# A change to a kernel

A Trainium2 kernel in raw Bass. Each change is traced through the code before it is run; then its result is given, and at the end why.

## The inputs

From the reference program:

~~~python
kernel_name = 'mk_decoder_preln_d1_seqx_r8_3f6fa4'
~~~

The reference program's inputs, by name, type and shape:

~~~text
x: float32 [16, 256, 128]
ctx_1024: float32 [16, 64, 128]
L0_attn_Wq: float32 [128, 128]
L0_attn_Wk: float32 [128, 128]
L0_attn_Wv: float32 [128, 128]
L0_attn_Wo: float32 [128, 128]
L0_attn_gamma: float32 [128]
L0_attn_beta: float32 [128]
L0_xattn_Wk: float32 [128, 128]
L0_xattn_Wv: float32 [128, 128]
L0_xattn_bv: float32 [128]
L0_xattn_Wq: float32 [128, 128]
L0_xattn_bq: float32 [128]
L0_xattn_Wo: float32 [128, 128]
L0_xattn_bo: float32 [128]
L0_ffn_Wr: float32 [128, 8]
L0_ffn_br: float32 [8]
L0_ffn_W1: float32 [8, 128, 512]
L0_ffn_b1: float32 [8, 512]
L0_ffn_W2: float32 [8, 512, 128]
L0_ffn_b2: float32 [8, 128]
~~~

## The kernel

This version passes the check below. Parts that the changes do not touch are left out, as marked.

~~~python
import concourse.bass as bass
from concourse import mybir
from contextlib import ExitStack
F32 = mybir.dt.float32
F32R = mybir.dt.float32r
BF16 = mybir.dt.bfloat16
ALU = mybir.AluOpType
ACT = mybir.ActivationFunctionType
AX = mybir.AxisListType
P = 128
B, S, E = 16, 256, 128
C = 64
H, D = 16, 8
NE, F = 8, 512
FB = F // P
TOK = 2 * S
NT = TOK // P
NP = B * S // TOK
NG, NJ = 4, 4
ROWS = 4 * D
VW = 32
LN_EPS = 1e-5
K_SCALE = float(D) ** -0.5
C_SCALE = float(E) ** -0.5
MASKED = -1e30
BISECTIONS = 25
WIDTH = 1.0 - (1.0 / NE) ** 0.5
CHUNKS = NE * FB
DVE_BLOCKS = 11
RB = 3
HB = 3
EARLY = 4
LAG = 2
SLOTS = CHUNKS + LAG + 2
LN_Z = 1
Z_STEPS = [
# ... lines 37 to 43 left out
A_STEPS = [
# ... lines 45 to 52 left out
    (28, "XO", 0, "m"), (28.5, "NA", 2, "-"), (33, "T3", 0, "m"),
]
X_STEPS = [
    (0.5, "LG", 0, "m"), (35.5, "GT", 0, "-"),
]
G_STEPS = [
    (1.5, "GA", 0, "s"), (10.5, "GA", 1, "t"), (11, "GA", 2, "s"), (13, "GA", 3, "t"),
]
SUM_AT = 24
BISECT_FROM = 2
FIRST_Z = [
    (0, "NZ", 0, "-"), (0.5, "T1", 0, "m"), (2, "Q", 0, "s"), (3, "K", 0, "t"), (3, "V", 0, "m"),
    (4, "wo", 0, "u"), (4, "xwk", 0, "v"), (4.2, "xwv", 0, "y"), (4.4, "xwo", 0, "m"),
# ... lines 66 to 74 left out
FIRST_A = [
# ... lines 76 to 92 left out
FIRST_LN_Z = (0, 1)
TABLES = ("wo", "bo", "xwk", "xwv", "xwo", "bias", "cT", "kp", "vp", "ka", "kc", "vo")
W_ORDER = [s[1:3] for s in sorted(FIRST_Z, key=lambda s: s[0]) if s[1] in TABLES]
BUFFERS = "stmuvy"
NO_BUFFER = "-"
class Phase:
    KINDS = [("Z", "W"), ("A", "Z"), ("X", "A", "Z"), ("X", "A", "Z", "G"), ("X", "A", "G"), ("X", "G"), ("G",)]
    LOOP, ROUNDS = 3, NP - 3
    def __init__(self, kind, g=None, f=None, a=None, z=None):
        self.g, self.f, self.a, self.z = g, f, a, z
        self.parts = self.KINDS[kind]
        self.once = kind < 2
        self.ln_z = FIRST_LN_Z[kind] if kind < 2 else LN_Z
        self.before = {b: sum(self.count(k, b) * (self.ROUNDS if k == self.LOOP else 1) for k in range(kind))
                       for b in BUFFERS}
        if kind == self.LOOP:
            for b in BUFFERS:
                if self.count(kind, b):
                    self.before[b] = g * self.count(kind, b) + self.before[b]
        self.order = {b: [s[1:3] for s in self.all_steps(self.parts) if s[3] == b] for b in BUFFERS}
    @staticmethod
    def all_steps(parts):
        lists = {"X": X_STEPS, "A": A_STEPS, "Z": Z_STEPS, "G": G_STEPS}
        if "X" in parts or "G" in parts:
            steps = [s for p in "XAZG" if p in parts for s in lists[p]]
        else:
            steps = FIRST_A if "A" in parts else FIRST_Z
        return sorted(steps, key=lambda s: s[0])
    @classmethod
    def count(cls, kind, b):
        return sum(s[3] == b for s in cls.all_steps(cls.KINDS[kind]))
    def fill(self, step):
        return self.before[step[3]] + self.order[step[3]].index(step[1:3])
    def find(self, name, n=0):
        return next(s for s in self.all_steps(self.parts) if s[1:3] == (name, n))
    def steps(self, slot):
        return [s for s in self.all_steps(self.parts) if int(s[0]) == slot]
def run_phases(eng, body):
    body(Phase(0, z=0))
    body(Phase(1, a=0, z=1))
    body(Phase(2, f=0, a=1, z=2))
    with eng.Fori(0, Phase.ROUNDS) as i:
        body(Phase(3, g=i, f=i + 1, a=i + 2, z=i + 3))
    body(Phase(4, g=NP - 3, f=NP - 2, a=NP - 1))
    body(Phase(5, g=NP - 2, f=NP - 1))
    body(Phase(6, g=NP - 1))
def bass_decoder_layer(nc, x, ctx_in, wq, wk, wv, wo, gamma, beta, xwk, xwv, xbv, xwq, xbq, xwo, xbo,
                       wr, br, w1, b1, w2, b2, out):
    x_v = x.rearrange("b (t p) e -> p (b t) e", p=P)
    out_v = out.rearrange("b (t p) e -> p (b t) e", p=P)
    ctx_v = ctx_in.rearrange("(n b) c e -> (b c) n e", b=2)
    ctx = ExitStack()
    with ctx:
        def sb(name, shape, dt=F32):
            return ctx.enter_context(nc.sbuf_tensor(name, shape, dt))
        def ps(name, shape):
            return ctx.enter_context(nc.psum_tensor(name, shape, F32))
        def sem(name):
            return ctx.enter_context(nc.semaphore(name))
        ident = sb("ident", [P, P])
        ident_bf = sb("ident_bf", [P, P], BF16)
        causal = sb("causal", [P, NG, P], BF16)
        zeros = sb("zeros", [NJ, 1, TOK])
        ones_r = sb("ones_r", [2, P], F32R)
        wT_hi = sb("wT_hi", [P, 4, P], F32R)
        wT_lo = sb("wT_lo", [P, 4, P], F32R)
# ... lines 159 to 172 left out
        w2_lo = sb("w2_lo", [P, CHUNKS, E], F32R)
        ka_hi = sb("ka_hi", [P, NP * P], F32R)
        ka_lo = sb("ka_lo", [P, NP * P], F32R)
        kc = sb("kc", [2, NP * P], F32R)
        vo_hi = sb("vo_hi", [P, NP, E], F32R)
        vo_lo = sb("vo_lo", [P, NP, E], F32R)
        x_t = sb("x_t", [P, NT, E])
# ... lines 180 to 212 left out
        x2, acc = sums[:, 0], sums[:, 1]
# ... lines 214 to 225 left out
        kc_lo = cT_lo[0:1, :]
        lgt = sb("lgt", [P, NT, NE])
        lmax = sb("lmax", [P, NT])
        above = sb("above", [P, NT, NE])
        lshift = sb("lshift", [P, NT])
        part = sb("part", [P, NT, NE])
        part2 = sb("part2", [P, NT, NE])
        part4 = sb("part4", [P, NT, 4])
        part8 = sb("part8", [P, NT, 2])
        crec2 = sb("crec2", [P, NT])
        mass = sb("mass", [P, NT])
        shift = sb("shift", [P, NT])
        gate0 = lgt
        gate = sb("gate", [P, NT, NE])
        xs = sb("xs", [P, NT, NE])
# ... lines 241 to 256 left out
        mask_base = sem("mask_base")
        const_made = sem("const_made")
# ... lines 259 to 271 left out
        full = {b: sem(f"full_{b}") for b in BUFFERS}
# ... lines 273 to 281 left out
        pool_turn = sem("pool_turn")
# ... lines 283 to 288 left out
        hlo_made = sem("hlo_made")
        second_done = sem("second_done")
        y_free = sem("y_free")
        above_made = sem("above_made")
        acc_begun = sem("acc_begun")
        gate_turn = sem("gate_turn")
        stored = sem("stored")
        block = ctx.enter_context(nc.Block())
        def filled(eng, ph, step):
            eng.wait_ge(full[step[3]], ph.fill(step) + 1)
        def drained(eng, ph, name, n=0):
            step = ph.find(name, n)
            eng.wait_ge(free[step[3]], ph.fill(step) + 1)
        def words(ap):
            return ap.bitcast(F32)
        def pair_of_heads(n):
            return prob[:, n // 2 % 2, 2 * (n % 2):2 * (n % 2) + 2, :]
        def blocks(ap, first):
            b = ap.rearrange("p (c t) -> p c t", t=P)
            return b[:, 0:3:2, :] if first else b[:, 1, :]
        def as_w2(ap):
            return ap.rearrange("p n f -> p (n f)").rearrange("p (c d) -> p c d", d=E)
        SPLIT = {"T1": ("z", 0, 3), "Q": ("z", 1, 3), "K": ("z", 2, 3),
                 "TA": ("a", 0, 4), "T2": ("a", 1, 4), "PT": ("a", 2, 4), "T3": ("a", 3, 4)}
        SPLIT_BUF = {"T1": (tT_hi, tT_lo), "Q": (q_hi, q_lo), "K": (k_hi, k_lo), "TA": (tT_hi, tT_lo),
                     "T2": (tT_hi, tT_lo), "PT": (cpT_hi, cpT_lo), "T3": (fT_hi, fT_lo)}
        SPLIT_SCALE = {"K": K_SCALE}
        STACK_DMAS = 3 * NG
        SQUARE = {"wo": 3, "xwk": 4, "xwv": 5, "xwo": 6}
        def hi_wait(eng, ph, name):
            k, at, n = SPLIT[name]
            pair = ph.z if k == "z" else ph.a
            eng.wait_ge(hi_made[k], pair * n + at + 1)
        @block.sync
        def _(sp):
            def row(v):
                return v.rearrange("(a e) -> a e", a=1)
# ... lines 326 to 334 left out
            sp.dma_start(wr_in[:, :], wr).then_inc(w_loaded, 16)
            sp.dma_start(xbo_b[:, :], row(xbo).to_broadcast([P, E])).then_inc(w_loaded, 16)
            sp.dma_start(br_b[:, :], row(br).to_broadcast([P, NE])).then_inc(w_loaded, 16)
            sp.dma_start(c_in[:, :, :], ctx_v).then_inc(c_loaded, 16)
            sp.dma_start(stage[:, :, :], w1.rearrange("n d f -> d n f")).then_inc(w1_loaded, 16)
            sp.wait_ge(const_made, 8)
            def stack_rows(ph):
                drained(sp, ph, "K")
                for r, src in enumerate((qk[:, 0:4:2, :], qk[:, 1:3, :], qk[:, 0:4:3, :])):
                    for g in range(NG):
                        sp.dma_start(words(stacks[r:P:4, :, g, :]), words(src[g * 32:(g + 1) * 32, :, :]))\
                          .then_inc(stacked, 16)
            def nm_rows(ph, b):
                drained(sp, ph, "MT", b)
                t = slice(b * S, (b + 1) * S)
                for g in range(NG):
                    for r, src in enumerate((nm_hi, nm_lo)):
                        sp.dma_start(words(qs[3 + 4 * r:P:ROWS, g, t]), words(src[g * NJ:(g + 1) * NJ, t]))\
                          .then_inc(nm_stacked[b], 16)
            def step(ph, s):
                name, n = s[1:3]
                if name == "V":
                    stack_rows(ph)
                if name == "MT":
                    nm_rows(ph, n)
                if (name, n) == ("SC", 15):
                    filled(sp, ph, s)
                    for r in range(2):
                        sp.dma_start(words(qs[3 + 4 * r:P:ROWS, :, :]), zeros[:, :, :].to_broadcast([NJ, NG, TOK]))\
                          .then_inc(nm_cleared, 16)
                if (name, n) == ("GA", NE // 2 - 1):
                    drained(sp, ph, name, n)
                    sp.dma_start(out_v[:, bass.ts(ph.g, NT), :], acc).then_inc(stored, 16)
                if name == "kc":
                    drained(sp, ph, name, n)
                    sp.dma_start(words(kc[1:2, n * TOK:(n + 1) * TOK]), words(kc_lo)).then_inc(kc_placed, 16)
                if (name, n) == ("vo", 1):
                    sp.wait_ge(w1_hi_made, 4)
                    sp.wait_ge(w1_lo_made, 4)
                    sp.dma_start(as_w2(stage[:, :, :]), w2.rearrange("n (c p) d -> p (n c) d", p=P)).then_inc(w2_loaded, 16)
            def body(ph):
                if "Z" in ph.parts and ph.a is not None:
                    sp.wait_ge(normed["z"], ph.z)
                    sp.dma_start(x_t[:, :, :], x_v[:, bass.ts(ph.z, NT), :]).then_inc(x_loaded, 16)
                if "A" in ph.parts:
                    if ph.f is not None:
                        sp.wait_ge(free["m"], ph.before["m"])
                    sp.dma_start(x_r[:, :, :], x_v[:, bass.ts(ph.a, NT), :]).then_inc(xr_loaded, 16)
                for t in range(SLOTS):
                    for s in ph.steps(t):
                        step(ph, s)
            run_phases(sp, body)
            sp.wait_ge(nm_cleared, 32 * NP)
            sp.wait_ge(stored, 16 * NP + 16)
        @block.gpsimd
        def _(pool):
            pool.memset(ident[:, :], 0.0).then_inc(ident_made, 1)
            pool.wait_ge(ident_made, 1)
            pool.affine_select(out=ident[:, :], in_=ident[:, :], compare_op=ALU.not_equal, fill=1.0, base=0,
                               pattern=[[-1, P]], channel_multiplier=1).then_inc(ident_made, 1)
            pool.memset(eps_t[:, :], LN_EPS).then_inc(mask_base, 1)
            pool.memset(minus_half[:, :], -0.5).then_inc(mask_base, 1)
            pool.wait_ge(mask_base, 2)
            steps_done = [0]
            def mark(ins):
                steps_done[0] += 1
                ins.then_inc(pool_step, 1)
            def settle():
                pool.wait_ge(pool_step, steps_done[0])
            def masks():
                pool.memset(words(qs[:, :, :]), 0.0).then_inc(const_made, 1)
                pool.memset(words(ks[:, :, :]), 1.0).then_inc(const_made, 1)
                pool.memset(v_t[:, :, :, :], 0.0).then_inc(mask_base, 1)
                pool.memset(causal[:, :, :], 0.0).then_inc(mask_base, 1)
                pool.wait_ge(mask_base, 4)
                pool.memset(v_t[:, :, :, D:D + 1], 1.0).then_inc(const_made, 1)
                pool.tensor_copy(ident_bf[:, :], ident[:, :]).then_inc(const_made, 1)
                pool.affine_select(out=causal[:, :, :], in_=causal[:, :, :], compare_op=ALU.is_ge, fill=MASKED,
                                   base=0, pattern=[[0, NG], [-1, P]], channel_multiplier=1).then_inc(const_made, 1)
                pool.memset(cp[:, :, :], 0.0).then_inc(const_made, 1)
                pool.memset(zeros[:, :, :], 0.0).then_inc(const_made, 1)
                pool.memset(words(ones_r[:, :]), 1.0).then_inc(const_made, 1)
            def mask(ph, s):
                drained(pool, ph, "SC", s[2])
                pool.sem_inc(pool_turn, 1)
                v = pair_of_heads(s[2])[:, :, 0:2 * P]
                pool.affine_select(out=v, in_=v, compare_op=ALU.is_ge, fill=0.0, base=0,
                                   pattern=[[0, 2], [0, 2], [1, P]], channel_multiplier=-1).then_inc(prob_made, 1)
            def inverse_deviation(k, at):
                pool.wait_ge(var_made[k], at * NT + NT)
                pool.tensor_tensor(vareps[:, :], mv[:, :, 1], eps_t[:, :], ALU.add).then_inc(vareps_made[k], 1)
                pool.wait_ge(vareps_made[k], at + 1)
                pool.tensor_tensor(rstd[:, :], vareps[:, :], minus_half[:, :], ALU.pow).then_inc(rstd_made[k], 1)
            def bisect(it):
                width = WIDTH * 0.5 ** (it + 1)
                settle()
                mark(pool.tensor_scalar(part[:, :, :], above[:, :, :], width, 0.0, ALU.subtract, ALU.max))
                settle()
                mark(pool.tensor_tensor(part2[:, :, :], part[:, :, :], part[:, :, :], ALU.mult))
                settle()
                mark(pool.tensor_tensor(part4[:, :, :], part2[:, :, 0:4], part2[:, :, 4:8], ALU.add))
                settle()
                mark(pool.tensor_tensor(part8[:, :, :], part4[:, :, 0:2], part4[:, :, 2:4], ALU.add))
                settle()
                mark(pool.tensor_tensor(mass[:, :], part8[:, :, 0], part8[:, :, 1], ALU.add))
                settle()
                if it < BISECTIONS - 1:
                    mark(pool.tensor_scalar(shift[:, :], mass[:, :], 1.0, width, ALU.is_ge, ALU.mult))
                    settle()
                    mark(pool.tensor_tensor(above[:, :, :], above[:, :, :],
                                            shift[:, :].unsqueeze(2).to_broadcast([P, NT, NE]), ALU.subtract))
                else:
                    pool.sem_inc(gate_turn, 1)
            def step(ph, s):
                name, n = s[1:3]
                if name == "SC":
                    mask(ph, s)
                if (name, n) == ("BT", 3):
                    inverse_deviation("a", ph.a * 3)
                if name == "XR":
                    pool.wait_ge(xr_loaded, ph.a * 16 + 16)
                    pool.tensor_tensor(x_r[:, :, :], x_r[:, :, :], wob[:, :].unsqueeze(1).to_broadcast([P, NT, E]),
                                       ALU.add).then_inc(xr_biased, 1)
                if name == "WO":
                    inverse_deviation("a", ph.a * 3 + 1)
                    drained(pool, ph, "WO")
                    pool.tensor_tensor(x1b[:, :, :], x1[:, :, :], xbo_b[:, :].unsqueeze(1).to_broadcast([P, NT, E]),
                                       ALU.add).then_inc(x1b_made, 1)
                if name == "XO":
                    inverse_deviation("a", ph.a * 3 + 2)
            def body(ph):
                if "W" in ph.parts:
                    inverse_deviation("z", ph.z)
                    masks()
                    for q in range(4):
                        e = slice(2 * q, 2 * q + 2)
                        pool.wait_ge(w1_hi_made, q + 1)
                        pool.tensor_tensor(w1_lo[:, e, :], stage[:, e, :], w1_hi[:, e, :], ALU.subtract)\
                            .then_inc(w1_lo_made, 1)
                    for n in range(EARLY):
                        mask(ph, ph.find("SC", n))
                    return
                for t in range(SLOTS):
                    if "Z" in ph.parts and t == ph.ln_z:
                        inverse_deviation("z", ph.z)
                    if "X" in ph.parts:
                        if t == 1:
                            pool.wait_ge(above_made, ph.f + 1)
                            pool.sem_inc(pool_turn, 1)
                        if t == SUM_AT:
                            pool.wait_ge(stored, ph.f * 16 + 16)
                            pool.sem_inc(pool_turn, 1)
                            pool.tensor_copy(acc, x2).then_inc(acc_begun, 1)
                        if BISECT_FROM <= t < BISECT_FROM + BISECTIONS:
                            bisect(t - BISECT_FROM)
                    for s in ph.steps(t):
                        step(ph, s)
                    for q in range(4):
                        c = slice(8 * q, 8 * q + 8)
                        if ph.once and t == W2_AT[q]:
                            pool.wait_ge(w2_hi_made, q + 1)
                            pool.tensor_tensor(w2_lo[:, c, :], as_w2(stage[:, :, :])[:, c, :], w2_hi[:, c, :],
                                               ALU.subtract).then_inc(w2_lo_made, 1)
                settle()
                pool.sem_inc(pool_turn, 1)
                pool.sem_clear(pool_step)
                steps_done[0] = 0
            run_phases(pool, body)
        @block.tensor
        def _(pe):
            def three(out_ap, w_hi, w_lo, m_hi, m_lo, start=True, stop=True):
                pe.matmul(out_ap, w_hi, m_lo, start=start, stop=False)
                pe.matmul(out_ap, w_lo, m_hi, start=False, stop=False)
                return pe.matmul(out_ap, w_hi, m_hi, start=False, stop=stop)
# ... lines 509 to 514 left out
            def transposes(dst, src):
                for k in range(NT):
                    last = pe.transpose(dst[:, k * P:(k + 1) * P], src[:, k, :], ident[:, :])
                return last
            def project_rows(dst, t_hi, t_lo, w_hi, w_lo):
                for k in range(NT):
                    w = slice(k * P, (k + 1) * P)
                    last = three(dst[:, w], t_hi[:, w], t_lo[:, w], w_hi, w_lo)
                return last
            def max_scores(ph, n, dst):
                b, kind = divmod(n // 2, 3)
                tile = 2 * b + (kind > 0)
                if n == 0:
# ... lines 528 to 530 left out
                    else:
                        pe.wait_ge(const_made, 8)
                gs, width = (range(NG), P) if kind == 0 else (range(2 * kind - 2, 2 * kind), S)
                for at, g in enumerate(gs):
# ... lines 535 to 544 left out
            def scores(ph, n, dst):
                b, g = divmod(n // 2, NG)
                if n % 8 == 0:
                    pair = ph.z if n < EARLY else ph.a
                    pe.wait_ge(nm_stacked[b], pair * 128 + 128)
                for first in (True, False):
                    for j in range(2):
                        r = slice(ROWS * (2 * (n % 2) + j), ROWS * (2 * (n % 2) + j + 1))
                        k0, q0, w = (0, 0, S) if first else (P, P, P)
                        last = pe.matmul(blocks(dst[:, j, 0:3 * P], first), ks[r, g, b * S + k0:b * S + k0 + P],
                                         qs[r, g, b * S + q0:b * S + q0 + w], start=True, stop=True)
                return last
            def values(ph, n, dst):
                b, g = divmod(n, NG)
                pe.wait_ge(prob_made, ph.a * 16 + 2 * n + 2)
                for first in (True, False):
                    for j in range(NJ):
                        o = dst[VW * j:VW * (j + 1), :]
                        last = pe.matmul(o[:, 0:S] if first else o[:, P:S], v_t[:, 2 * b + (not first), g * NJ + j, :],
                                         blocks(prob[:, n % 2, j, :], first), start=first, stop=True,
                                         skip_group_check=not first)
                return last
            def step(ph, s):
# ... lines 568 to 628 left out
                        w = slice(k * P, (k + 1) * P)
                        last = three(dst[:, k * NE:(k + 1) * NE], fT_hi[:, w], fT_lo[:, w], wr_hi[:, :], wr_lo[:, :])
                if name == "GA":
                    pe.wait_ge(y_free, ph.g * NE + NE)
                    for e in range(2):
                        for k in range(NT):
                            w = slice(k * P, (k + 1) * P)
# ... lines 636 to 658 left out
                if name == "vo":
                    last = project_rows(dst, vp_hi, vp_lo, xT_hi["xwo"], xT_lo["xwo"])
                last.then_inc(full[buf], 1)
            def first_product(ph, c):
                e, fb = divmod(c, FB)
                if c == 0:
                    pe.wait_ge(free["m"], ph.before["m"])
                    for b in "uvy":
                        pe.wait_ge(free[b], ph.before[b])
                    pe.wait_ge(w1_lo_made, 4)
                    pe.wait_ge(w2_lo_made, 4)
# ... lines 670 to 675 left out
            def second_product(ph, c):
                e, fb = divmod(c, FB)
                pe.wait_ge(hlo_made, ph.f * CHUNKS + c + 1)
                if fb == 0 and e > 0:
                    pe.wait_ge(y_free, ph.f * NE + e)
                three(y_ps[:, :], w2_hi[:, c, :], w2_lo[:, c, :], h_hi[:, c % HB, :], h_lo[:, c % HB, :],
                      start=(fb == 0), stop=(fb == FB - 1)).then_inc(second_done, 1)
            def body(ph):
                for t in range(SLOTS):
                    if "X" in ph.parts and t < CHUNKS:
                        first_product(ph, t)
                    if "X" in ph.parts and 0 <= t - LAG < CHUNKS:
                        second_product(ph, t - LAG)
                    for s in ph.steps(t):
                        step(ph, s)
            run_phases(pe, body)
        @block.scalar
        def _(act):
# ... lines 694 to 698 left out
            def table(ph, s):
# ... lines 700 to 726 left out
                ins.then_inc(table_hi, 1)
            def step(ph, s):
                t, name, n, buf = s
                if (name, n) in W_ORDER:
                    table(ph, s)
                if name in SPLIT:
                    filled(act, ph, s)
                    if name == "Q" and ph.a is not None:
                        act.wait_ge(stacked, ph.z * 16 * STACK_DMAS)
                    act.activation(SPLIT_BUF[name][0][:, :], ps_of[buf], ACT.Copy,
                                   scale=SPLIT_SCALE.get(name, 1.0)).then_inc(hi_made[SPLIT[name][0]], 1)
                if name == "SC":
                    filled(act, ph, s)
                    if n >= 4:
                        filled(act, ph, ph.find("PV", n // 2 - 2))
                    act.activation(pair_of_heads(n), halves[buf][:, :, 0:3 * P], ACT.Exp).then_inc(free[buf], 1)
                if name == "PV":
                    filled(act, ph, s)
                    act.activation(attT[:, n // NG, n % NG, :], ps_of[buf][:, 0:S], ACT.Copy).then_inc(free[buf], 1)
                if name == "XS":
                    act.wait_ge(cmax_made, ph.a + 1)
                    for k in range(NT):
                        h0 = (k // 2) * C
                        last = act.activation(cp[:, k, h0:h0 + C], ps_of[buf][:, k * C:(k + 1) * C], ACT.Exp,
                                              bias=cmax[:, k:k + 1], accum_out=csum[:, k:k + 1])
                    last.then_inc(free[buf], 1)
# ... lines 753 to 763 left out
                    act.wait_ge(hr_made, ph.f * DVE_BLOCKS + c + 1)
                    act.activation(h_hi[:, c % HB, :], hr[:, c % RB, :], ACT.Copy).then_inc(h_free, 1)
            def evacuate_y(ph, e):
                if "G" in ph.parts and e % 2 == 0:
                    filled(act, ph, ph.find("GA", e // 2))
                act.wait_ge(second_done, ph.f * CHUNKS + FB * (e + 1))
                act.activation(y_sb[:, e, :], y_ps[:, :], ACT.Identity,
                               bias=biasT[:, CHUNKS + e:CHUNKS + e + 1]).then_inc(y_free, 1)
            def body(ph):
                for t in range(SLOTS):
                    if "X" in ph.parts and t < CHUNKS:
                        hidden(ph, t)
                    c = t - LAG
                    if "X" in ph.parts and 0 <= c < CHUNKS and c % FB == FB - 1:
                        evacuate_y(ph, c // FB)
                    for s in ph.steps(t):
                        step(ph, s)
                    if "W" in ph.parts and t == 4:
                        act.wait_ge(w_loaded, 16 * 10)
                        act.activation(xwq_hi[:, :], w_in[:, 7, :], ACT.Copy)
                        act.activation(wr_hi[:, :], wr_in[:, :], ACT.Copy).then_inc(small_hi, 1)
                    for q in range(4):
                        e, c = slice(2 * q, 2 * q + 2), slice(8 * q, 8 * q + 8)
                        if "W" in ph.parts and t == W1_AT[q]:
                            act.wait_ge(w1_loaded, 16)
                            act.activation(w1_hi[:, e, :], stage[:, e, :], ACT.Copy).then_inc(w1_hi_made, 1)
                        if ph.once and "A" in ph.parts and t == W2_AT[q]:
                            act.wait_ge(w2_loaded, 16)
                            act.activation(w2_hi[:, c, :], as_w2(stage[:, :, :])[:, c, :], ACT.Copy)\
                               .then_inc(w2_hi_made, 1)
            run_phases(act, body)
        @block.vector
        def _(dve):
            steps_done = [0]
            def mark(ins):
                steps_done[0] += 1
                ins.then_inc(dve_step, 1)
            def settle():
                dve.wait_ge(dve_step, steps_done[0])
            dve.sem_inc(stored, 16)
            def setup():
                dve.wait_ge(set_hi, 1)
                dve.tensor_tensor(wT_lo[:, 0:2, :], sbuf_s[:, 0:2, 0:P], wT_hi[:, 0:2, :], ALU.subtract)
                dve.tensor_tensor(wT_lo[:, 2, :].rearrange("p (h d) -> p h d", d=D),
                                  sbuf_s[:, 2, 0:P].rearrange("p (d h) -> p h d", h=H),
                                  wT_hi[:, 2, :].rearrange("p (h d) -> p h d", d=D), ALU.subtract).then_inc(set_free, 1)
                mark(dve.tensor_copy(bq_hi[:, 0:1], vec[:, 3:4]))
                mark(dve.tensor_copy(bq_hi[:, 1:2], vec[:, 3:4]))
                settle()
                dve.tensor_tensor(bq_lo[:, 0:1], vec[:, 3:4], bq_hi[:, 0:1], ALU.subtract)
                dve.tensor_tensor(bq_lo[:, 1:2], vec[:, 3:4], bq_hi[:, 0:1], ALU.subtract).then_inc(small_lo, 0 + 1)
            def table(ph, s):
                t, name, n, buf = s
# ... lines 817 to 843 left out
            def statistics(k, src):
                for n in range(NT):
                    mark(dve.bn_stats(st6[:, n, :], src[:, n, :]))
                settle()
                for n in range(NT):
                    dve.bn_aggr(mv[:, n, :], st6[:, n, :]).then_inc(var_made[k], 1)
            def normalise(k, at, src):
                dve.wait_ge(rstd_made[k], at + 1)
                for n in range(NT):
                    ins = dve.tensor_scalar(ln[:, n, :], src[:, n, :], mv[:, n, 0:1], rstd[:, n:n + 1],
                                            ALU.subtract, ALU.mult)
                ins.then_inc(normed[k], 1)
            def step(ph, s):
# ... lines 857 to 887 left out
                if name == "MT":
# ... lines 889 to 891 left out
                    settle()
                    dve.tensor_tensor(nm_lo[:, w], src[0:H, w], nm_hi[:, w], ALU.subtract).then_inc(free[buf], 1)
                if name == "BT":
                    filled(dve, ph, s)
# ... lines 896 to 898 left out
                    dve.tensor_tensor(att[:, n, :].rearrange("p (h d) -> p h d", d=D), v[:, :, 0:D],
                                      rden[:, n, :].unsqueeze(2).to_broadcast([P, H, D]), ALU.mult).then_inc(free[buf], 1)
                    if n == 3:
                        drained(dve, ph, "BT", 3)
# ... lines 903 to 907 left out
                if name == "WO":
                    filled(dve, ph, s)
                    dve.wait_ge(xr_biased, ph.a + 1)
                    dve.tensor_tensor(x1[:, :, :], x_r[:, :, :], src.rearrange("p (k e) -> p k e", e=E),
                                      ALU.add).then_inc(free[buf], 1)
                    drained(dve, ph, "WO")
                    statistics("a", x1)
                if name == "XS":
                    filled(dve, ph, s)
                    dve.tensor_reduce(cmax[:, :], src[:, 0:NT * C].rearrange("p (k c) -> p k c", c=C), AX.X,
                                      ALU.max, negate=True).then_inc(cmax_made, 1)
                if name == "XO":
                    settle()
                    filled(dve, ph, s)
                    dve.wait_ge(x1b_made, ph.a + 1)
                    if ph.f is not None:
                        dve.wait_ge(acc_begun, ph.f + 1)
                    for k in range(NT):
                        ins = dve.scalar_tensor_tensor(out=x2[:, k, :], in0=src[:, k * E:(k + 1) * E],
# ... lines 927 to 931 left out
                if name == "LG":
                    filled(dve, ph, s)
                    dve.tensor_tensor(lgt[:, :, :], src[:, 0:NT * NE].rearrange("p (k e) -> p k e", e=NE),
                                      br_b[:, :].unsqueeze(1).to_broadcast([P, NT, NE]), ALU.add).then_inc(free[buf], 1)
                    drained(dve, ph, "LG")
                    mark(dve.tensor_scalar(xs[:, :, :], lgt[:, :, :], 0.5, None, ALU.mult))
                    settle()
                    mark(dve.tensor_reduce(lmax[:, :], xs[:, :, :], AX.X, ALU.max))
                    settle()
                    mark(dve.tensor_scalar(lshift[:, :], lmax[:, :], -1.0, None, ALU.add))
                    settle()
                    dve.tensor_tensor(above[:, :, :], xs[:, :, :],
                                      lshift[:, :].unsqueeze(2).to_broadcast([P, NT, NE]), ALU.subtract)\
                       .then_inc(above_made, 1)
                if name == "GT":
                    gates(ph)
                if name == "GA":
                    if n == 0:
                        dve.wait_ge(acc_begun, ph.g + 1)
                    else:
                        drained(dve, ph, "GA", n - 1)
                    filled(dve, ph, s)
# ... lines 954 to 962 left out
            def gates(ph):
                dve.wait_ge(gate_turn, ph.f + 1)
                mark(dve.reciprocal(crec2[:, :], mass[:, :]))
                settle()
                mark(dve.tensor_tensor(gate0[:, :, :], part2[:, :, :],
                                       crec2[:, :].unsqueeze(2).to_broadcast([P, NT, NE]), ALU.mult))
                settle()
                mark(dve.scalar_tensor_tensor(out=gate[:, :, :], in0=gate0[:, :, :], scalar=1e-9,
                                              in1=gate0[:, :, :], op0=ALU.is_gt, op1=ALU.mult))
            def hidden_relu(ph, c):
                if c >= RB:
                    dve.wait_ge(hlo_made, ph.f * CHUNKS + c - RB + 1)
                dve.wait_ge(h_full, ph.f * CHUNKS + c + 1)
                dve.tensor_scalar(hr[:, c % RB, :], h_ps[:, c % 2, :], biasT[:, c:c + 1], 0.0, ALU.add, ALU.max)\
                   .then_inc(hr_made, 1)
            def hidden_lo(ph, c):
                dve.wait_ge(h_free, ph.f * CHUNKS + c + 1)
                dve.tensor_tensor(h_lo[:, c % HB, :], hr[:, c % RB, :], h_hi[:, c % HB, :], ALU.subtract)\
                   .then_inc(hlo_made, 1)
            def body(ph):
                for t in range(SLOTS):
                    if "X" in ph.parts and t < CHUNKS:
                        if t < DVE_BLOCKS:
                            hidden_relu(ph, t)
                        if 0 < t <= DVE_BLOCKS:
                            hidden_lo(ph, t - 1)
                        if t >= DVE_BLOCKS:
                            hidden_lo(ph, t)
                    if "Z" in ph.parts and t == ph.ln_z:
                        dve.wait_ge(x_loaded, ph.z * 16 + 16)
                        statistics("z", x_t)
                        if ph.a is None:
                            setup()
                    for s in ph.steps(t):
                        step(ph, s)
                    if "W" in ph.parts and t == 4:
                        dve.wait_ge(small_hi, 1)
                        dve.tensor_tensor(wr_lo[:, :], wr_in[:, :], wr_hi[:, :], ALU.subtract)
                        dve.tensor_tensor(xwq_lo[:, :], w_in[:, 7, :], xwq_hi[:, :], ALU.subtract).then_inc(small_lo, 1)
                settle()
                dve.sem_clear(dve_step)
                steps_done[0] = 0
            run_phases(dve, body)
_INS = ["x", "ctx_1024", "L0_attn_Wq", "L0_attn_Wk", "L0_attn_Wv", "L0_attn_Wo", "L0_attn_gamma", "L0_attn_beta",
        "L0_xattn_Wk", "L0_xattn_Wv", "L0_xattn_bv", "L0_xattn_Wq", "L0_xattn_bq", "L0_xattn_Wo", "L0_xattn_bo",
        "L0_ffn_Wr", "L0_ffn_br", "L0_ffn_W1", "L0_ffn_b1", "L0_ffn_W2", "L0_ffn_b2"]
_OUTS = [((B, S, E), "float32")]
def kernel(**inputs):
# ... lines 1011 to 1016 left out
    for name in _INS:
        a = _np.ascontiguousarray(inputs[name])
        arrays[f"in_{name}_dram"] = a
        args.append(nc.dram_tensor(f"in_{name}_dram", a.shape, _mybir.dt.from_np(a.dtype), kind="ExternalInput").ap())
    for i, (shape, dtype) in enumerate(_OUTS):
        dt = _mybir.dt.from_np(_np.dtype(dtype))
        args.append(nc.dram_tensor(f"out_{i}_dram", shape, dt, kind="ExternalOutput").ap())
# ... lines 1024 to 1027 left out
~~~

## The check

Each version is built for the chip and then run in the instruction-level simulator with its race detector on. The run must end, and the outputs must be finite and agree with the reference within bounds. A version can fail by a data race, a semaphore race, a deadlock, NaN or inf, wrong values, a read of memory that it has not written, or a refusal by the build. The simulator fills memory that was never written with NaN and refuses most reads of bytes that still belong to an earlier tile.

## Change 1, to the kernel above

~~~diff
--- before.py
+++ after.py
@@ -23,8 +23,6 @@
 K_SCALE = float(D) ** -0.5
 C_SCALE = float(E) ** -0.5
 MASKED = -1e30
-BISECTIONS = 25
-WIDTH = 1.0 - (1.0 / NE) ** 0.5
 CHUNKS = NE * FB
 DVE_BLOCKS = 11
 RB = 3
@@ -53,13 +51,12 @@
     (28, "XO", 0, "m"), (28.5, "NA", 2, "-"), (33, "T3", 0, "m"),
 ]
 X_STEPS = [
-    (0.5, "LG", 0, "m"), (35.5, "GT", 0, "-"),
+    (0.5, "LG", 0, "m"), (7.5, "GT", 0, "-"),
 ]
 G_STEPS = [
-    (1.5, "GA", 0, "s"), (10.5, "GA", 1, "t"), (11, "GA", 2, "s"), (13, "GA", 3, "t"),
+    (10.5, "GA", 0, "s"), (18.5, "GA", 1, "t"), (26.5, "GA", 2, "s"), (34.5, "GA", 3, "t"),
 ]
-SUM_AT = 24
-BISECT_FROM = 2
+SUM_AT = 3
 FIRST_Z = [
     (0, "NZ", 0, "-"), (0.5, "T1", 0, "m"), (2, "Q", 0, "s"), (3, "K", 0, "t"), (3, "V", 0, "m"),
     (4, "wo", 0, "u"), (4, "xwk", 0, "v"), (4.2, "xwv", 0, "y"), (4.4, "xwo", 0, "m"),
@@ -96,10 +93,10 @@
 BUFFERS = "stmuvy"
 NO_BUFFER = "-"
 class Phase:
-    KINDS = [("Z", "W"), ("A", "Z"), ("X", "A", "Z"), ("X", "A", "Z", "G"), ("X", "A", "G"), ("X", "G"), ("G",)]
-    LOOP, ROUNDS = 3, NP - 3
-    def __init__(self, kind, g=None, f=None, a=None, z=None):
-        self.g, self.f, self.a, self.z = g, f, a, z
+    KINDS = [("Z", "W"), ("A", "Z"), ("X", "A", "Z", "G"), ("X", "A", "G"), ("X", "G")]
+    LOOP, ROUNDS = 2, NP - 2
+    def __init__(self, kind, f=None, a=None, z=None):
+        self.kind, self.f, self.a, self.z = kind, f, a, z
         self.parts = self.KINDS[kind]
         self.once = kind < 2
         self.ln_z = FIRST_LN_Z[kind] if kind < 2 else LN_Z
@@ -108,7 +105,7 @@
         if kind == self.LOOP:
             for b in BUFFERS:
                 if self.count(kind, b):
-                    self.before[b] = g * self.count(kind, b) + self.before[b]
+                    self.before[b] = f * self.count(kind, b) + self.before[b]
         self.order = {b: [s[1:3] for s in self.all_steps(self.parts) if s[3] == b] for b in BUFFERS}
     @staticmethod
     def all_steps(parts):
@@ -123,6 +120,10 @@
         return sum(s[3] == b for s in cls.all_steps(cls.KINDS[kind]))
     def fill(self, step):
         return self.before[step[3]] + self.order[step[3]].index(step[1:3])
+    def fill_before(self, step):
+        last = max(self.kind - 1, self.LOOP)
+        order = [s[1:3] for s in self.all_steps(self.KINDS[last]) if s[3] == step[3]]
+        return self.before[step[3]] - self.count(last, step[3]) + order.index(step[1:3])
     def find(self, name, n=0):
         return next(s for s in self.all_steps(self.parts) if s[1:3] == (name, n))
     def steps(self, slot):
@@ -130,12 +131,10 @@
 def run_phases(eng, body):
     body(Phase(0, z=0))
     body(Phase(1, a=0, z=1))
-    body(Phase(2, f=0, a=1, z=2))
     with eng.Fori(0, Phase.ROUNDS) as i:
-        body(Phase(3, g=i, f=i + 1, a=i + 2, z=i + 3))
-    body(Phase(4, g=NP - 3, f=NP - 2, a=NP - 1))
-    body(Phase(5, g=NP - 2, f=NP - 1))
-    body(Phase(6, g=NP - 1))
+        body(Phase(2, f=i, a=i + 1, z=i + 2))
+    body(Phase(3, f=NP - 2, a=NP - 1))
+    body(Phase(4, f=NP - 1))
 def bass_decoder_layer(nc, x, ctx_in, wq, wk, wv, wo, gamma, beta, xwk, xwv, xbv, xwq, xbq, xwo, xbo,
                        wr, br, w1, b1, w2, b2, out):
     x_v = x.rearrange("b (t p) e -> p (b t) e", p=P)
@@ -152,7 +151,6 @@
         ident = sb("ident", [P, P])
         ident_bf = sb("ident_bf", [P, P], BF16)
         causal = sb("causal", [P, NG, P], BF16)
-        zeros = sb("zeros", [NJ, 1, TOK])
         ones_r = sb("ones_r", [2, P], F32R)
         wT_hi = sb("wT_hi", [P, 4, P], F32R)
         wT_lo = sb("wT_lo", [P, 4, P], F32R)
@@ -173,7 +171,9 @@
         w2_lo = sb("w2_lo", [P, CHUNKS, E], F32R)
         ka_hi = sb("ka_hi", [P, NP * P], F32R)
         ka_lo = sb("ka_lo", [P, NP * P], F32R)
-        kc = sb("kc", [2, NP * P], F32R)
+        few_rows = sb("few_rows", [P, 1, NP * P], F32R)
+        kc = few_rows[0:2, 0, :]
+        zeros = few_rows[32:32 + NJ, :, 0:TOK].bitcast(F32)
         vo_hi = sb("vo_hi", [P, NP, E], F32R)
         vo_lo = sb("vo_lo", [P, NP, E], F32R)
         x_t = sb("x_t", [P, NT, E])
@@ -226,15 +226,21 @@
         kc_lo = cT_lo[0:1, :]
         lgt = sb("lgt", [P, NT, NE])
         lmax = sb("lmax", [P, NT])
-        above = sb("above", [P, NT, NE])
-        lshift = sb("lshift", [P, NT])
+        below = sb("below", [P, NT, NE])
+        over = sb("over", [P, NT * NE, NE])
+        excess = sb("excess", [P, NT, NE])
+        moments = sb("moments", [P, 3, NT, NE])
+        halves4 = sb("halves4", [P, 3 * NT, 4])
+        halves2 = sb("halves2", [P, 3 * NT, 2])
+        power = sb("power", [P, 3, NT])
+        half = sb("half", [P, NT])
+        disc = sb("disc", [P, 3, NT])
+        root = sb("root", [P, NT])
+        bound = sb("bound", [P, NT])
         part = sb("part", [P, NT, NE])
         part2 = sb("part2", [P, NT, NE])
-        part4 = sb("part4", [P, NT, 4])
-        part8 = sb("part8", [P, NT, 2])
         crec2 = sb("crec2", [P, NT])
         mass = sb("mass", [P, NT])
-        shift = sb("shift", [P, NT])
         gate0 = lgt
         gate = sb("gate", [P, NT, NE])
         xs = sb("xs", [P, NT, NE])
@@ -289,7 +295,7 @@
         hlo_made = sem("hlo_made")
         second_done = sem("second_done")
         y_free = sem("y_free")
-        above_made = sem("above_made")
+        excess_made = sem("excess_made")
         acc_begun = sem("acc_begun")
         gate_turn = sem("gate_turn")
         stored = sem("stored")
@@ -364,7 +370,7 @@
                           .then_inc(nm_cleared, 16)
                 if (name, n) == ("GA", NE // 2 - 1):
                     drained(sp, ph, name, n)
-                    sp.dma_start(out_v[:, bass.ts(ph.g, NT), :], acc).then_inc(stored, 16)
+                    sp.dma_start(out_v[:, bass.ts(ph.f, NT), :], acc).then_inc(stored, 16)
                 if name == "kc":
                     drained(sp, ph, name, n)
                     sp.dma_start(words(kc[1:2, n * TOK:(n + 1) * TOK]), words(kc_lo)).then_inc(kc_placed, 16)
@@ -394,7 +400,8 @@
                                pattern=[[-1, P]], channel_multiplier=1).then_inc(ident_made, 1)
             pool.memset(eps_t[:, :], LN_EPS).then_inc(mask_base, 1)
             pool.memset(minus_half[:, :], -0.5).then_inc(mask_base, 1)
-            pool.wait_ge(mask_base, 2)
+            pool.memset(half[:, :], 0.5).then_inc(mask_base, 1)
+            pool.wait_ge(mask_base, 3)
             steps_done = [0]
             def mark(ins):
                 steps_done[0] += 1
@@ -406,13 +413,13 @@
                 pool.memset(words(ks[:, :, :]), 1.0).then_inc(const_made, 1)
                 pool.memset(v_t[:, :, :, :], 0.0).then_inc(mask_base, 1)
                 pool.memset(causal[:, :, :], 0.0).then_inc(mask_base, 1)
-                pool.wait_ge(mask_base, 4)
+                pool.wait_ge(mask_base, 5)
                 pool.memset(v_t[:, :, :, D:D + 1], 1.0).then_inc(const_made, 1)
                 pool.tensor_copy(ident_bf[:, :], ident[:, :]).then_inc(const_made, 1)
                 pool.affine_select(out=causal[:, :, :], in_=causal[:, :, :], compare_op=ALU.is_ge, fill=MASKED,
                                    base=0, pattern=[[0, NG], [-1, P]], channel_multiplier=1).then_inc(const_made, 1)
                 pool.memset(cp[:, :, :], 0.0).then_inc(const_made, 1)
-                pool.memset(zeros[:, :, :], 0.0).then_inc(const_made, 1)
+                pool.memset(words(few_rows[:, :, :]), 0.0).then_inc(const_made, 1)
                 pool.memset(words(ones_r[:, :]), 1.0).then_inc(const_made, 1)
             def mask(ph, s):
                 drained(pool, ph, "SC", s[2])
@@ -425,26 +432,47 @@
                 pool.tensor_tensor(vareps[:, :], mv[:, :, 1], eps_t[:, :], ALU.add).then_inc(vareps_made[k], 1)
                 pool.wait_ge(vareps_made[k], at + 1)
                 pool.tensor_tensor(rstd[:, :], vareps[:, :], minus_half[:, :], ALU.pow).then_inc(rstd_made[k], 1)
-            def bisect(it):
-                width = WIDTH * 0.5 ** (it + 1)
-                settle()
-                mark(pool.tensor_scalar(part[:, :, :], above[:, :, :], width, 0.0, ALU.subtract, ALU.max))
+            def sum_of_eight(out, src, rows):
+                mark(pool.tensor_tensor(halves4[:, 0:rows, :], src[:, :, 0:4], src[:, :, 4:8], ALU.add))
+                settle()
+                mark(pool.tensor_tensor(halves2[:, 0:rows, :], halves4[:, 0:rows, 0:2], halves4[:, 0:rows, 2:4], ALU.add))
+                settle()
+                mark(pool.tensor_tensor(out, halves2[:, 0:rows, 0], halves2[:, 0:rows, 1], ALU.add))
+                settle()
+            def threshold(ph):
+                count, first, second = power[:, 0, :], power[:, 1, :], power[:, 2, :]
+                pool.wait_ge(excess_made, ph.f + 1)
+                pool.sem_inc(pool_turn, 1)
+                mark(pool.tensor_scalar(moments[:, 0, :, :], excess[:, :, :], 1.0, None, ALU.is_lt))
+                settle()
+                mark(pool.tensor_tensor(moments[:, 1, :, :], moments[:, 0, :, :], below[:, :, :], ALU.mult))
+                settle()
+                mark(pool.tensor_tensor(moments[:, 2, :, :], moments[:, 1, :, :], below[:, :, :], ALU.mult))
+                settle()
+                sum_of_eight(power[:, :, :].rearrange("p m k -> p (m k)"),
+                             moments[:, :, :, :].rearrange("p m k e -> p (m k) e"), 3 * NT)
+                mark(pool.tensor_scalar(disc[:, 0, :], second, 1.0, None, ALU.subtract))
+                mark(pool.tensor_tensor(disc[:, 1, :], first, first, ALU.mult))
+                mark(pool.tensor_tensor(part[:, :, :], below[:, :, :],
+                                        count.unsqueeze(2).to_broadcast([P, NT, NE]), ALU.mult))
+                settle()
+                mark(pool.tensor_tensor(disc[:, 2, :], disc[:, 0, :], count, ALU.mult))
+                settle()
+                mark(pool.tensor_tensor(disc[:, 0, :], disc[:, 1, :], disc[:, 2, :], ALU.subtract))
+                settle()
+                mark(pool.tensor_tensor(root[:, :], disc[:, 0, :], half[:, :], ALU.pow))
+                settle()
+                mark(pool.tensor_tensor(bound[:, :], first, root[:, :], ALU.subtract))
+                settle()
+                mark(pool.tensor_tensor(part2[:, :, :], part[:, :, :],
+                                        bound[:, :].unsqueeze(2).to_broadcast([P, NT, NE]), ALU.subtract))
+                settle()
+                mark(pool.tensor_scalar(part[:, :, :], part2[:, :, :], 0.0, None, ALU.max))
                 settle()
                 mark(pool.tensor_tensor(part2[:, :, :], part[:, :, :], part[:, :, :], ALU.mult))
                 settle()
-                mark(pool.tensor_tensor(part4[:, :, :], part2[:, :, 0:4], part2[:, :, 4:8], ALU.add))
-                settle()
-                mark(pool.tensor_tensor(part8[:, :, :], part4[:, :, 0:2], part4[:, :, 2:4], ALU.add))
-                settle()
-                mark(pool.tensor_tensor(mass[:, :], part8[:, :, 0], part8[:, :, 1], ALU.add))
-                settle()
-                if it < BISECTIONS - 1:
-                    mark(pool.tensor_scalar(shift[:, :], mass[:, :], 1.0, width, ALU.is_ge, ALU.mult))
-                    settle()
-                    mark(pool.tensor_tensor(above[:, :, :], above[:, :, :],
-                                            shift[:, :].unsqueeze(2).to_broadcast([P, NT, NE]), ALU.subtract))
-                else:
-                    pool.sem_inc(gate_turn, 1)
+                sum_of_eight(mass[:, :], part2[:, :, :], NT)
+                pool.sem_inc(gate_turn, 1)
             def step(ph, s):
                 name, n = s[1:3]
                 if name == "SC":
@@ -478,15 +506,12 @@
                     if "Z" in ph.parts and t == ph.ln_z:
                         inverse_deviation("z", ph.z)
                     if "X" in ph.parts:
-                        if t == 1:
-                            pool.wait_ge(above_made, ph.f + 1)
-                            pool.sem_inc(pool_turn, 1)
+                        if t == 2:
+                            threshold(ph)
                         if t == SUM_AT:
                             pool.wait_ge(stored, ph.f * 16 + 16)
                             pool.sem_inc(pool_turn, 1)
                             pool.tensor_copy(acc, x2).then_inc(acc_begun, 1)
-                        if BISECT_FROM <= t < BISECT_FROM + BISECTIONS:
-                            bisect(t - BISECT_FROM)
                     for s in ph.steps(t):
                         step(ph, s)
                     for q in range(4):
@@ -629,7 +654,7 @@
                         w = slice(k * P, (k + 1) * P)
                         last = three(dst[:, k * NE:(k + 1) * NE], fT_hi[:, w], fT_lo[:, w], wr_hi[:, :], wr_lo[:, :])
                 if name == "GA":
-                    pe.wait_ge(y_free, ph.g * NE + NE)
+                    pe.wait_ge(y_free, ph.f * NE + 2 * n + 2)
                     for e in range(2):
                         for k in range(NT):
                             w = slice(k * P, (k + 1) * P)
@@ -764,8 +789,9 @@
                     act.wait_ge(hr_made, ph.f * DVE_BLOCKS + c + 1)
                     act.activation(h_hi[:, c % HB, :], hr[:, c % RB, :], ACT.Copy).then_inc(h_free, 1)
             def evacuate_y(ph, e):
-                if "G" in ph.parts and e % 2 == 0:
-                    filled(act, ph, ph.find("GA", e // 2))
+                if e % 2 == 0:
+                    s = ph.find("GA", e // 2)
+                    act.wait_ge(full[s[3]], ph.fill_before(s) + 1)
                 act.wait_ge(second_done, ph.f * CHUNKS + FB * (e + 1))
                 act.activation(y_sb[:, e, :], y_ps[:, :], ACT.Identity,
                                bias=biasT[:, CHUNKS + e:CHUNKS + e + 1]).then_inc(y_free, 1)
@@ -938,16 +964,23 @@
                     settle()
                     mark(dve.tensor_reduce(lmax[:, :], xs[:, :, :], AX.X, ALU.max))
                     settle()
-                    mark(dve.tensor_scalar(lshift[:, :], lmax[:, :], -1.0, None, ALU.add))
+                    mark(dve.tensor_tensor(below[:, :, :], xs[:, :, :],
+                                           lmax[:, :].unsqueeze(2).to_broadcast([P, NT, NE]), ALU.subtract))
                     settle()
-                    dve.tensor_tensor(above[:, :, :], xs[:, :, :],
-                                      lshift[:, :].unsqueeze(2).to_broadcast([P, NT, NE]), ALU.subtract)\
-                       .then_inc(above_made, 1)
+                    mark(dve.tensor_tensor(over[:, :, :].rearrange("p (k i) j -> p k i j", i=NE),
+                                           below[:, :, :].unsqueeze(2).to_broadcast([P, NT, NE, NE]),
+                                           below[:, :, :].unsqueeze(3).to_broadcast([P, NT, NE, NE]), ALU.subtract))
+                    settle()
+                    mark(dve.scalar_tensor_tensor(out=over[:, :, :], in0=over[:, :, :], scalar=0.0,
+                                                  in1=over[:, :, :], op0=ALU.max, op1=ALU.mult))
+                    settle()
+                    dve.tensor_reduce(excess[:, :, :].rearrange("p k e -> p (k e)"), over[:, :, :], AX.X, ALU.add)\
+                       .then_inc(excess_made, 1)
                 if name == "GT":
                     gates(ph)
                 if name == "GA":
                     if n == 0:
-                        dve.wait_ge(acc_begun, ph.g + 1)
+                        dve.wait_ge(acc_begun, ph.f + 1)
                     else:
                         drained(dve, ph, "GA", n - 1)
                     filled(dve, ph, s)
~~~

### Trace

1. The hunks in order.
- Constants: BISECTIONS and WIDTH go.
- X_STEPS and G_STEPS: GT moves from 35.5 to 7.5; GA 0..3 move to 10.5, 18.5, 26.5, 34.5 on s, t, s, t. SUM_AT becomes 3.
- Phase: five kinds, LOOP 2, ROUNDS 6, `g` dropped, `fill_before` added.
- run_phases: one phase fewer in front, one fewer at the end.
- Buffers: `few_rows` holds `kc` and `zeros`; router scratch is replaced.
- Semaphore: `above_made` becomes `excess_made`.
- SP: the store uses `ph.f`.
- Pool: `half` memset, `mask_base` waits 3 and 5, whole `few_rows` memset, `threshold` for `bisect`.
- PE: GA waits `ph.f * NE + 2 * n + 2`.
- ACT: `evacuate_y` waits on the previous phase's GA.
- DVE: LG builds `below`, `over`, `excess`; GA waits `acc_begun` with `ph.f`.

2. Does the pair count close? NP = 16*256/512 = 8. Z covers 0, 1, then 2..7 in six trips; A covers 0, then 1..6, then 7; f covers 0..5, 6, 7. `before` for kind 2 is phases 0 and 1 plus f times its own count; later kinds count it six times. Each pair passes each part once.

3. Can the later GA slots starve? SLOTS = 32+2+2 = 36, so 34.5 runs. ACT evacuates expert e at slot 4e+5: e=1 at 9, e=3 at 17, e=5 at 25, e=7 at 33. GA n wants y_free = 8f+2n+2, available from slots 9, 17, 25, 33. PE's second product for c=4e+3 sits at the same slot, ahead of its GA. No cycle there.

4. Is `y_sb` overwritten early? `act.wait_ge(full[s[3]], ph.fill_before(s) + 1)` guards even e. In a loop trip `before - count(2) + index + 1` is exactly the preceding trip's GA fill. For kind 3, last = 2; for kind 4, last = 3. At f=0 there is no earlier GA; the target is at most `before`, so it is met by old fills. Whether it could be negative depends on unprinted step lists; phases 0 and 1 together hold two Z parts and one A part, which makes that unlikely. The odd e shares its pair's GA, which reads both experts.

5. Does the sum buffer hold? Pool at slot 3 waits `stored >= 16f+16`. At f=0 DVE's `sem_inc(stored, 16)` meets it; at f=1 the store after GA 3 of pair 0 supplies 32; at f=7 the target is 128, and the final target is 144. `x2` of pair f was followed by statistics on which pool's XO inverse deviation waits, so pool sees it written. XO at slot 28 waits `acc_begun` f+1, set at slot 3, before overwriting `x2`. GA 0 waits the same count, and GA 1..3 chain through `drained`. SP's store at slot 34 waits GA 3; the next phase's loads merely start later.

6. Can GT at slot 7 lock DVE against pool? GT waits `gate_turn` f+1; pool raises it at slot 2 after `excess_made` f+1, made by DVE at slot 0. Pool's slots 0 and 1 need early DVE statistics only. No printed wait points back to DVE slot 7 or later.

7. Is the closed form right? `over[k,i,j] = below[j] - below[i]`, clipped by max and multiplied by itself: the squared excess. Summed over j and compared with 1, it marks the support. With count k and moments s1, s2, `root = sqrt(s1^2 - k(s2-1))` and `bound = s1 - root`, which is k times the threshold. `part2` becomes k^2 (z - tau)^2 and GT divides by `mass`. Could the root be negative? k*s2 - s1^2 is k times the sum about the mean, at most k times the sum about the support minimum, which is below k. Equality at the limit needs zero variance, so rounding has slack. No NaN.

8. Do the shapes and pool hazards fit? `power` flattened is [128,12], `moments` [128,12,8], `halves4` [128,12,4]. Every dependent pool pair has `settle()` between; the three unsettled marks write `disc[0]`, `disc[1]` and `part`, from settled inputs. Operands are SBUF, legal for GpSimd. `over`'s broadcast has three free dims on DVE; the Trainium skill speaks of 3-D patterns for `s3s3d3_tt` beside a separate channel count, which fits. Space: 6400 bytes leave and 6192 arrive.

9. Cross-engine reuse of router scratch: DVE rewrites `below`, `excess` and `lgt` at the next LG, after its gates waited `gate_turn`, which follows pool's last read. Pool rewrites `part2` and `mass` after the next `excess_made`, behind gates in DVE order. Those accesses are ordered.

10. Is `kc` still safe under the memset? Pool now clears rows 0 and 1 in phase 0. `const_made` still totals eight, and SP waits 8 before its row 1 DMA. Row 0 is written in `table`, left out; `max_scores` on PE also waits `const_made` 8, and SP's stacking cannot precede it. Whether the kc product follows that wait depends on lines left out. `zeros` is rows 32..35, 512 of 1024 words, cleared by the same memset.

11. Is `gate` settled before GA 0 reads it? The last instruction of `gates` is `mark(dve.scalar_tensor_tensor(out=gate...` with no settle. Formerly GT at 35.5 met the settle at phase end. Now the reader is DVE itself at slot 10. The Trainium skill's VectorE page warns that the drain does not make a same-engine read-after-write safe, so a wait is needed. GA's `acc_begun` does not cover it. MT and WO settle, and BT must order its `rden`; whether one lies in slots 8 to 10, or GA settles first, stands in lines left out. This is a possible race, not a shown one; hidden ReLU work also lies between.

12. Weighing: schedule, counts, mathematics, space and the pool chain close on printed lines. The riskiest new access is the read of `gate` at slot 10. The second is row 0 of `kc`. Neither is an established fault, so the forecast leans to a pass, with a data race on `gate` as the main alternative.

Verdict before the run: it passes the check (chance of passing: 62 in 100).

### Result

The version passed the check. It also gave the right result on a Trainium2 chip.

## Why change 1 passed

A near version failed with a data race:

~~~text
RaceCondition: Serialization hazard (Pool instruction with Q7 core 2 writing SBUF partitions 32-47 then Pool instruction with Q7 core 0 writing SBUF partitions 32-47): the earlier instruction is Pool instruction #20 and engine Pool is only synchronized with Pool instructions through #16 when the current instruction issues; two Q7 cores both reading, or both writing, the same 16 SBUF partitions at the same time can corrupt data and hang the Pool engine (seen on trn2 hardware). Make the Pool engine wait for the earlier instruction's completion before it issues the current one.
Earlier instruction:
[cut]
~~~

From that version to this one:

~~~diff
--- before.py
+++ after.py
@@ -172,7 +172,7 @@
         ka_hi = sb("ka_hi", [P, NP * P], F32R)
         ka_lo = sb("ka_lo", [P, NP * P], F32R)
-        rows36 = sb("rows36", [32 + NJ, 1, NP * P], F32R)
-        kc = rows36[0:2, 0, :]
-        zeros = rows36[32:32 + NJ, :, 0:TOK].bitcast(F32)
+        few_rows = sb("few_rows", [P, 1, NP * P], F32R)
+        kc = few_rows[0:2, 0, :]
+        zeros = few_rows[32:32 + NJ, :, 0:TOK].bitcast(F32)
         vo_hi = sb("vo_hi", [P, NP, E], F32R)
         vo_lo = sb("vo_lo", [P, NP, E], F32R)
@@ -420,5 +420,5 @@
                                    base=0, pattern=[[0, NG], [-1, P]], channel_multiplier=1).then_inc(const_made, 1)
                 pool.memset(cp[:, :, :], 0.0).then_inc(const_made, 1)
-                pool.memset(zeros[:, :, :], 0.0).then_inc(const_made, 1)
+                pool.memset(words(few_rows[:, :, :]), 0.0).then_inc(const_made, 1)
                 pool.memset(words(ones_r[:, :]), 1.0).then_inc(const_made, 1)
             def mask(ph, s):
@@ -443,4 +443,5 @@
                 count, first, second = power[:, 0, :], power[:, 1, :], power[:, 2, :]
                 pool.wait_ge(excess_made, ph.f + 1)
+                pool.sem_inc(pool_turn, 1)
                 mark(pool.tensor_scalar(moments[:, 0, :, :], excess[:, :, :], 1.0, None, ALU.is_lt))
                 settle()
@@ -654,5 +655,5 @@
                         last = three(dst[:, k * NE:(k + 1) * NE], fT_hi[:, w], fT_lo[:, w], wr_hi[:, :], wr_lo[:, :])
                 if name == "GA":
-                    pe.wait_ge(y_free, ph.f * NE + NE)
+                    pe.wait_ge(y_free, ph.f * NE + 2 * n + 2)
                     for e in range(2):
                         for k in range(NT):
~~~

The easiest place to break is Pool's clearing of `zeros`, which this change moves from its own `[NJ, 1, TOK]` tensor to rows 32 to 35 of a shared one. The near version cleared only that view, with `pool.memset(zeros[:, :, :], 0.0)`.

The rule comes from the message: two Q7 cores must not both write the same 16 partitions unless Pool is synchronized with the earlier instruction when it issues the current one. Cores count from the operand's start partition, so the near memset put core 0 on partitions 32-47. An earlier instruction starting at partition 0 uses core 2 there. The message gives it as Pool instruction #20, with Pool synchronized only through #16. The printed message is cut before it shows that instruction. By Pool's printed lines, #20 is `pool.memset(cp[:, :, :], 0.0)`, the line just ahead of the clear. No `wait_ge` stands between the two. The Trainium skill's GPSIMD page agrees that consecutive Pool instructions are no barrier between cores.

The passing line is `pool.memset(words(few_rows[:, :, :]), 0.0)` on a `[P, 1, NP * P]` tensor. It starts at partition 0, so core 2 serves 32-47 in both instructions. In the kernel before the change, `zeros` had a tensor of its own, addressed from its first partition, and the clear needed no wait.

The trace in hindsight. The forecast was right, but the trace did not test the place where the near version broke. Step 10 found that `zeros` is "cleared by the same memset" and checked only its bytes and the `const_made` count. Step 8 checked Pool operands for memory and settles. Neither asked which Q7 core serves partitions 32-47.

Recounted: 6400 bytes leave, 6192 arrive, and `const_made` totals eight.

Steps 4, 10 and 11 rested partly on left-out lines. The passing run settles for the simulator that `gate` and row 0 of `kc` raise no detected race; the right chip result shows no harm in that run. Which line orders `gate` was not traced.

To carry over. When a change moves a Pool operand to a different start partition, count the Q7 cores from that start. Then check that, among reads and among writes, each group of 16 partitions keeps the same core as in the preceding Pool instructions, or that a wait for the earlier instruction's completion or an explicit drain stands between them.
